# A change to a kernel

A Trainium2 kernel in Tile for eight cores. Each change is traced through the code before it is run; then its result is given, and at the end why.

## The inputs

From the reference program:

~~~python
kernel_name = 'mk_macaron_d1_jaxref_r4_6d1dfb'
~~~

The reference program's inputs, by name, type and shape, before any split over the cores:

~~~text
L0_attn_x: bfloat16 [4, 1024, 256]
L0_attn_proj_w: bfloat16 [2, 256, 1024]
L0_attn_proj_b: bfloat16 [2, 1024]
L0_attn_reto_w: bfloat16 [2, 256, 256]
L0_attn_reto_b: bfloat16 [2, 256]
L0_attn_ln1_g: bfloat16 [2, 256]
L0_attn_ln1_b: bfloat16 [2, 256]
L0_attn_ln2_g: bfloat16 [2, 256]
L0_attn_ln2_b: bfloat16 [2, 256]
L0_attn_ffn1_w: bfloat16 [2, 256, 1024]
L0_attn_ffn1_b: bfloat16 [2, 1024]
L0_attn_ffn2_w: bfloat16 [2, 1024, 256]
L0_attn_ffn2_b: bfloat16 [2, 256]
L0_attn_lnf_g: bfloat16 [256]
L0_attn_lnf_b: bfloat16 [256]
L0_ffn_router_w: bfloat16 [256, 16]
L0_ffn_router_bias: bfloat16 [16]
L0_ffn_expert_gate_w: bfloat16 [15, 256, 128]
L0_ffn_expert_up_w: bfloat16 [15, 256, 128]
L0_ffn_expert_down_w: bfloat16 [15, 128, 256]
L0_ffn_conv_w: bfloat16 [128, 256, 3]
L0_ffn_shared_up_w: bfloat16 [256, 128]
L0_ffn_shared_down_w: bfloat16 [128, 256]
~~~

## The kernel

This version passes the check below.

~~~python
import numpy as np
import concourse.bass as bass
import concourse.tile as tile
from concourse import mybir
from concourse.libnrt import PhysicalAddress, get_dma_mask_from_physical, logical_to_physical_core_id
F32 = mybir.dt.float32
BF = mybir.dt.bfloat16
F16 = mybir.dt.float16
ACT = mybir.ActivationFunctionType
ALU = mybir.AluOpType
AX = mybir.AxisListType
EPS = 1e-5
NE = 15
T = 256
NB = 3
DVE_EVERY = 2
AHEAD = 200
GROUP = [list(range(8))]
def input_shard_spec():
    return {"L0_attn_x": (("core_a", "core_b"), None, None)}
def _consts():
    head = np.arange(256) // 16
    gam = 1.0 - 2.0 ** (-5.0 - head.astype(np.float64))
    n = np.arange(T)
    def chan(a):
        return a.reshape(2, 128, -1).transpose(1, 0, 2).reshape(128, -1)
    gq = chan(gam[:, None] ** (n[None, :] - 128.0))
    gk = chan(gam[:, None] ** (128.0 - n[None, :]))
    g = np.concatenate([gq, gk], 1).astype(np.float32)
    p = np.arange(128)
    blk = (p[:, None] // 16 == p[None, :] // 16).astype(np.float64)
    pm = ((p[:, None] % 32) // 16 == (np.arange(32)[None, :] // 16)).astype(np.float64)
    ev = ((p // 16) % 2 == 0).astype(np.float64)[:, None]
    f = np.concatenate([ev, 1 - ev, pm, blk], 1).astype(np.float32)
    sel = np.zeros((16, NE, 128))
    for e in range(NE):
        sel[e, e, :] = 1.0
    sel = sel.reshape(16, NE * 128).astype(np.float16)
    r = np.zeros((2, 128, 12), np.float32)
    g256 = chan((gam ** 256)[:, None])
    for par in range(2):
        r[par, :, 0:2] = g256 if par else 0.0
        r[par, :, 2:4] = g256 ** 3 if par else g256
        r[par, :, 4:6] = g256 ** 2
        r[par, :, 6:8] = g256 if par else 0.0
        r[par, :, 8] = par
        r[par, :, 9] = 1 - par
        r[par, :, 10] = par
        r[par, :, 11] = 1.0
        r[par, 0:2, 11] = par
    return g, f, sel, r.reshape(2 * 128, 12)
def kernel(tc, ins, outs):
    nc = tc.nc
    g_np, f_np, s_np, r_np = _consts()
    g_d = nc.inline_tensor(g_np, name="c_g")
    f_d = nc.inline_tensor(f_np, name="c_f")
    s_d = nc.inline_tensor(s_np, name="c_s")
    r_d = nc.inline_tensor(r_np, name="c_r")
    x_d = ins["L0_attn_x"][0]
    out = outs[0]
    with (
        tc.sbuf_pool(name="const", bufs=1) as cp,
        tc.sbuf_pool(name="wts", bufs=1) as wp,
        tc.sbuf_pool(name="act", bufs=1) as ap,
        tc.sbuf_pool(name="work", bufs=3) as wk,
        tc.sbuf_pool(name="small", bufs=3) as sm,
        tc.psum_pool(name="ps", bufs=4) as ps,
    ):
        body = tc.block(name="body", schedule_with_timeline_sim=True)
        body.__enter__()
        vpid = nc.vector.partition_id()
        partner = (vpid // 2) * 2 + (1 - vpid % 2)
        dum = cp.tile([1, 2], F32, name="dum")
        nc.vector.memset(dum[:], 0.0)
        nc.scalar.activation(dum[:], dum[:], ACT.Silu)
        xb = [ap.tile([128, 2, 256], BF, name=f"xb{s}") for s in range(2)]
        xq = ap.tile([128, 2, 2, 256], BF, name="xq", tag="gathered1_B")
        nc.sync.dma_start(xq[:], x_d[0:2 * T, :].rearrange("(q t p) d -> p q t d", p=128, t=2))
        cf = cp.tile([128, f_np.shape[1]], F32, name="cf")
        nhalf = cp.tile([128, 4], F32, name="nhalf")[:]
        nc.gpsimd.memset(nhalf, -0.5)
        def on_diagonal(dt, name, op=ALU.is_equal):
            t = cp.tile([128, 128], dt, name=name)
            nc.gpsimd.memset(t[:], 1.0)
            nc.gpsimd.affine_select(t[:], t[:], pattern=[[1, 128]], compare_op=op, fill=0.0, base=0, channel_multiplier=-1)
            return t[:]
        ident32 = on_diagonal(F32, "ident32")
        ident = on_diagonal(F16, "ident")
        par = nc.sync.partition_id() % 2
        rw = wp.tile([128, 2, 16], BF, name="rw")
        nc.scalar.dma_start(rw[:], ins["L0_ffn_router_w"][:, :].rearrange("(p j) e -> p j e", j=2))
        xh = ap.tile([4, 256], BF, name="xh")
        nc.vector.tensor_copy(xb[0][:], xq[:, bass.ds(vpid % 2, 1), :, :].rearrange("p q t d -> p (q t) d"))
        nc.scalar.dma_start(xh[0:2, :], x_d[T - 2:T, :])
        gw = wp.tile([128, NE, 2, 128], BF, name="gw")
        uw = wp.tile([128, NE, 2, 128], BF, name="uw")
        dw = wp.tile([128, NE, 256], BF, name="dw")
        def load_experts(e0, e1):
            es = slice(e0, e1)
            nc.sync.dma_start(gw[:, es], ins["L0_ffn_expert_gate_w"][es].rearrange("e (p j) i -> p e j i", j=2))
            nc.sync.dma_start(uw[:, es], ins["L0_ffn_expert_up_w"][es].rearrange("e (p j) i -> p e j i", j=2))
            nc.sync.dma_start(dw[:, es], ins["L0_ffn_expert_down_w"][es].rearrange("e i h -> i e h"))
        load_experts(0, 2)
        rb = wp.tile([128, 16], BF, name="rb")
        nc.scalar.dma_start(rb[:], ins["L0_ffn_router_bias"][:].partition_broadcast(128))
        sel = cp.tile([16, NE, 128], F16, name="sel")
        nc.scalar.dma_start(sel[:], s_d[:, :].rearrange("p (e m) -> p e m", m=128))
        load_experts(2, 4)
        nc.sync.dma_start(xb[1][:], x_d[bass.ds(par * T + 2 * T, T), :].rearrange("(t p) d -> p t d", p=128))
        nc.sync.dma_start(xh[2:4, :], x_d[bass.ds(par * T + 2 * T - 2, 2), :])
        load_experts(4, 7)
        load_experts(7, 11)
        load_experts(11, 15)
        fac = cp.tile([128, 12], F32, name="fac")
        nc.sync.dma_start(fac[:], r_d[bass.ds(par * 128, 128), :])
        cw = ap.tile([128, 768], BF, name="cw", tag="gathered0_B")
        nc.sync.dma_start(cw[:], ins["L0_ffn_conv_w"][:, :, :].rearrange("i h k -> i (h k)"))
        suw = wp.tile([128, 2, 128], BF, name="suw")
        nc.sync.dma_start(suw[:], ins["L0_ffn_shared_up_w"][:, :].rearrange("(p j) i -> p j i", j=2))
        sdw = wp.tile([128, 256], BF, name="sdw")
        nc.sync.dma_start(sdw[:], ins["L0_ffn_shared_down_w"][:, :])
        ev = cf[:, 0:1]
        od = cf[:, 1:2]
        pmask = cf[:, 2:34]
        blk = cf[:, 34:162]
        vec = cp.tile([52, 128], BF, name="vec")
        row = 0
        vrow = {}
        for nm in ("ln1_g", "ln1_b", "ln2_g", "ln2_b"):
            nc.sync.dma_start(vec[row:row + 4, :], ins["L0_attn_" + nm][:, :].rearrange("l (j p) -> (l j) p", p=128))
            vrow[nm] = row
            row += 4
        for nm in ("proj_b", "ffn1_b"):
            nc.sync.dma_start(vec[row:row + 16, :], ins["L0_attn_" + nm][:, :].rearrange("l (j p) -> (l j) p", p=128))
            vrow[nm] = row
            row += 16
        nvec = row
        gg = cp.tile([128, 2, 2, T], F32, name="gg")
        nc.sync.dma_start(gg[:], g_d[:, :].rearrange("p (a j n) -> p a j n", a=2, j=2))
        nc.sync.dma_start(cf[:], f_d[:, :])
        pw, ow, f1w, f2w = [], [], [], []
        frow = cp.tile([128, 2 * 256], BF, name="frow")
        nc.vector.memset(frow[:], 0.0)
        for l in range(2):
            t = wp.tile([128, 2, 1024], BF, name=f"pw{l}")
            nc.sync.dma_start(t[:], ins["L0_attn_proj_w"][l].rearrange("(j p) n -> p j n", p=128))
            pw.append(t)
            nc.sync.dma_start(frow[0:1, l * 256:l * 256 + 256], ins["L0_attn_proj_b"][l:l + 1, 512:768])
            t = wp.tile([128, 2, 256], BF, name=f"ow{l}")
            nc.sync.dma_start(t[:], ins["L0_attn_reto_w"][l].rearrange("(j p) n -> p j n", p=128))
            ow.append(t)
            t = wp.tile([128, 2, 1024], BF, name=f"f1w{l}")
            nc.sync.dma_start(t[:], ins["L0_attn_ffn1_w"][l].rearrange("(j p) n -> p j n", p=128))
            f1w.append(t)
            t = wp.tile([128, 8, 256], BF, name=f"f2w{l}")
            nc.sync.dma_start(t[:], ins["L0_attn_ffn2_w"][l].rearrange("(j p) n -> p j n", p=128))
            f2w.append(t)
        obias = cp.tile([128, 4, 256], BF, name="obias")
        for l in range(2):
            nc.sync.dma_start(obias[:, 2 * l], ins["L0_attn_reto_b"][l:l + 1, :].rearrange("o d -> (o d)").partition_broadcast(128))
            nc.sync.dma_start(obias[:, 2 * l + 1], ins["L0_attn_ffn2_b"][l:l + 1, :].rearrange("o d -> (o d)").partition_broadcast(128))
        lnf = cp.tile([128, 2, 256], BF, name="lnf")
        nc.sync.dma_start(lnf[:, 0], ins["L0_attn_lnf_g"][:].partition_broadcast(128))
        nc.sync.dma_start(lnf[:, 1], ins["L0_attn_lnf_b"][:].partition_broadcast(128))
        identb = on_diagonal(BF, "identb")
        caus = on_diagonal(F16, "caus", ALU.is_ge)
        ones = cp.tile([128, 128], BF, name="ones")
        nc.vector.memset(ones[:], 0.0)
        nc.vector.memset(ones[0:1, :], 1.0)
        vpads = []
        for s in range(2):
            v = ap.tile([128, 2, 8, 64], F16, name=f"vpad{s}")
            nc.vector.memset(v[:], 0.0)
            vpads.append(v)
        cwT = wp.tile([128, 3, 2, 128], BF, name="cwT")
        vecT = cp.tile([128, nvec], F32, name="vecT")
        hbx = cp.tile([128, 16], F32, name="hbx")
        def prep_conv():
            for k in range(3):
                for j in range(2):
                    pt = ps.tile([128, 8, 128], BF, name="ptc", tag="accB", bufs=1)[:, 0]
                    nc.tensor.transpose(pt, cw[:].rearrange("p (h s) -> p h s", s=6)[:, :, j * 3 + k], identb)
                    nc.scalar.copy(cwT[:, k, j], pt)
        def prep_vec():
            pv0 = ps.tile([128, 1024], BF, name="pv0", tag="accB", bufs=1)[:, 0:nvec]
            nc.tensor.transpose(pv0, vec[:nvec, :], identb[0:nvec, 0:nvec])
            nc.vector.tensor_copy(vecT[:], pv0)
            nc.vector.tensor_scalar(hbx[:], vecT[:, vrow["proj_b"]:vrow["proj_b"] + 16], 0.5, None, op0=ALU.mult)
        def behind(inst, lead):
            tc.add_manual_dep(inst.ins, lead.ins.name, mybir.DependencyInfo(mybir.DependencyClass.NoSync, mybir.DependencyReason.DATA), reason="issue order")
        table = {"now": "silu", "silu": [], "gelu": []}
        def in_turn(kind, inst):
            if kind != table["now"]:
                table["now"] = kind
                table[kind] = []
            other = table["gelu" if kind == "silu" else "silu"]
            for o in other:
                behind(inst, o)
            table[kind].append(inst)
        def col(nm, i):
            return vecT[:, vrow[nm] + i:vrow[nm] + i + 1]
        hb = {}
        tal = {}
        own = {}
        def ahead(f):
            def g(*a, **k):
                with tc.high_priority(offset=AHEAD):
                    return f(*a, **k)
            return g
        class Stream:
            def __init__(self, s):
                self.s = s
                self.n = "AB"[s]
                self.x1 = self.at([128, 2, 256], F32, "x1")
                self.y = self.at([128, 2, 256], F32, "y")
            def at(self, shape, dt, name):
                return ap.tile(shape, dt, name=f"{name}_{self.n}", tag=f"{name}_{self.n}")
            def st(self, shape, dt, name, bufs=2):
                return sm.tile(shape, dt, name=f"{name}_{self.n}", tag=f"{name}_{self.n}", bufs=bufs)
            @ahead
            def stats(self, src, twice=False):
                mv = self.st([128, 2, 2], F32, "mv")
                n = 4 if twice else 2
                rs = self.st([128, 4], F32, "rs")[:, 0:n]
                ve = self.st([128, 4], F32, "ve")[:, 0:n]
                for t in range(2):
                    st = self.st([128, 6], F32, "bst", 4)
                    nc.vector.bn_stats(st[:], src[:, t])
                    nc.vector.bn_aggr(mv[:, t], st[:])
                nc.vector.tensor_scalar(ve[:, 0:2], mv[:, :, 1], EPS, None, op0=ALU.add)
                if twice:
                    nc.vector.tensor_scalar(ve[:, 2:4], mv[:, :, 1], 1.0 + EPS, EPS * EPS, op0=ALU.mult, op1=ALU.add)
                self.last_pow = nc.gpsimd.tensor_tensor(rs, ve, nhalf[:, 0:n], op=ALU.pow)
                return mv, rs
            @ahead
            def normalise(self, dst, src, mv, rs):
                nm = self.st([128, 2], F32, "nm")
                nc.vector.scalar_tensor_tensor(nm[:], mv[:, :, 0], -1.0, rs, op0=ALU.mult, op1=ALU.mult)
                nc.vector.tensor_scalar(dst[:, 0], src[:, 0], mv[:, 0, 0:1], rs[:, 0:1], op0=ALU.subtract, op1=ALU.mult)
                nc.scalar.activation(dst[:, 1], src[:, 1], ACT.Identity, bias=nm[:, 1:2], scale=rs[:, 1:2])
            @ahead
            def to_channels(self, xn, dst, g, b):
                pt = ps.tile([128, 2, 2, T], F16, name="pt", tag="acc" + self.n, bufs=1)
                for t in range(2):
                    for j in range(2):
                        nc.tensor.transpose(pt[:, 0, j, t * 128:(t + 1) * 128], xn[:, t, j * 128:(j + 1) * 128], ident)
                nc.scalar.activation(dst[:, 0], pt[:, 0, 0], ACT.Identity, bias=b(0), scale=g(0))
                nc.vector.tensor_scalar(dst[:, 1], pt[:, 0, 1], g(1), b(1), op0=ALU.mult, op1=ALU.add)
            @ahead
            def moe_in(self, xsrc, first):
                mv, rs = self.stats(xsrc)
                self.xn = xn = self.at([128, 2, 256], F32, "xn")
                if first and self.s == 0:
                    for t in range(2):
                        nc.vector.tensor_scalar(xn[:, t], xsrc[:, t], mv[:, t, 0:1], rs[:, t:t + 1], op0=ALU.subtract, op1=ALU.mult)
                else:
                    self.normalise(xn, xsrc, mv, rs)
                self.xnT = xnT = self.at([128, 2, 2 + T], F16, "xnT")
                self.xnL = xnL = self.at([128, 2, T], BF, "xnL")
                pt = ps.tile([128, 2, T], F32, name="ptf", tag="acc" + self.n, bufs=1)
                for t in range(2):
                    for j in range(2):
                        nc.tensor.transpose(pt[:, j, t * 128:(t + 1) * 128], xn[:, t].rearrange("p (c j) -> p c j", j=2)[:, :, j], ident32)
                nc.scalar.copy(xnT[:, :, 2:2 + T], pt[:])
                nc.vector.tensor_tensor(xnL[:], pt[:], xnT[:, :, 2:2 + T], op=ALU.subtract)
            def halo_send(self):
                hin = self.st([128, 4], F16, "hin", 1)
                nc.gpsimd.tensor_copy(hin[:].rearrange("p (j k) -> p j k", j=2), self.xnT[:, :, T:T + 2])
                hall = self.at([128, 8, 4], F16, "hall")
                with tc.collective(replica_groups=GROUP, shared_outs=[hall[:]], sems=1, stream=self.n) as cc:
                    (rv,) = cc.sems
                    inc = cc.remote_dma_broadcast_einops(hall[:], hin[:], remote_sem=rv, repeat="R p f -> S p R f")
                    cc.wait_inc(rv, inc, acquire=[hall[:]])
                hb[self.s] = hall
            def halo_recv(self):
                dst = self.xnT[:, :, 0:2]
                def slot(k):
                    return hb[k][:, bass.ds(partner, 1), :].rearrange("p r (j k) -> p (r j) k", j=2)
                if self.s == 0:
                    nc.vector.tensor_scalar(dst, slot(0), fac[:, 8:9], None, op0=ALU.mult)
                else:
                    ht = self.st([128, 2, 2], F32, "ht", 1)
                    nc.vector.tensor_scalar(ht[:], slot(0), fac[:, 9:10], None, op0=ALU.mult)
                    nc.vector.scalar_tensor_tensor(dst, slot(1), fac[:, 10:11], ht[:], op0=ALU.mult, op1=ALU.add)
            @ahead
            def router(self):
                lg_ps = ps.tile([128, 16, 2, 16], F32, name="lg_ps", tag="acc" + self.n, bufs=1)[:, 0]
                for t in range(2):
                    for j in range(2):
                        ts = slice(t * 128, (t + 1) * 128)
                        for k, xs in enumerate((self.xnT[:, j, 2 + t * 128:2 + (t + 1) * 128], self.xnL[:, j, ts])):
                            mm = nc.tensor.matmul(lg_ps[:, t], xs, rw[:, j], start=(t + j + k == 0), stop=(j + k == 2), skip_group_check=True)
                            if t + j + k == 0:
                                lead = mm
                            else:
                                behind(mm, lead)
                st = self.st
                lg = st([128, 2, 16], F32, "lg", 1)
                nc.vector.tensor_tensor(lg[:], lg_ps[:], rb[:].unsqueeze(1).to_broadcast([128, 2, 16]), op=ALU.add)
                m8 = st([128, 2, 8], F32, "m8", 1)
                for t in range(2):
                    nc.vector.max(m8[:, t], lg[:, t])
                ex = st([128, 2, 16], F32, "ex", 1)
                nc.vector.tensor_tensor(ex[:], lg[:], m8[:, :, 0:1].to_broadcast([128, 2, 16]), op=ALU.subtract)
                nc.scalar.activation(ex[:], ex[:], ACT.Tanh, scale=0.5)
                dn = st([128, 2, 16], F32, "dn", 1)
                nc.vector.tensor_scalar(dn[:], ex[:], -1.0, 1.0, op0=ALU.mult, op1=ALU.add)
                nc.vector.reciprocal(dn[:], dn[:])
                self.msk = msk = st([128, 2, 16], F32, "msk", 1)
                nc.vector.tensor_tensor(msk[:], lg[:], m8[:, :, 1:2].to_broadcast([128, 2, 16]), op=ALU.is_ge)
                zz = st([128, 2], F32, "zz", 1)
                nc.vector.tensor_reduce(zz[:], dn[:], axis=AX.X, op=ALU.add)
                nc.vector.tensor_scalar(zz[:], zz[:], 8.0, 1e-6, op0=ALU.subtract, op1=ALU.mult)
                nc.vector.scalar_tensor_tensor(msk[:].rearrange("p a b -> p (a b)"), dn[:].rearrange("p a b -> p (a b)"), 0.5, msk[:].rearrange("p a b -> p (a b)"), op0=ALU.subtract, op1=ALU.mult)
                s12 = st([128, 2], F32, "s12", 1)
                nc.vector.tensor_reduce(s12[:], msk[:], axis=AX.X, op=ALU.add)
                nc.vector.tensor_tensor(s12[:], zz[:], s12[:], op=ALU.add)
                nc.vector.reciprocal(s12[:], s12[:])
                nc.vector.tensor_tensor(msk[:], msk[:], s12[:].unsqueeze(2).to_broadcast([128, 2, 16]), op=ALU.mult)
                ct_ps = ps.tile([16, 2, T], F32, name="ct_ps", tag="acc" + self.n, bufs=1)[:, 0]
                for t in range(2):
                    nc.tensor.transpose(ct_ps[:, t * 128:(t + 1) * 128], msk[:, t], ident32)
                self.cT = ct = self.at([16, T], F16, "cT")
                nc.vector.tensor_copy(ct[:], ct_ps)
                if self.pe_bc < 8:
                    dr = tc.dram_tile([16, T], F16, name=f"ctd_{self.n}_{self.first}")
                    nc.sync.dma_start(dr[:], ct[:])
                    self.bc = self.at([128, NE + 1, T], F16, "big")
                    for e0 in range(0, NE, 5):
                        self.last_bc = nc.sync.dma_start(self.bc[:, e0:e0 + 5], dr[e0:e0 + 5, :].rearrange("e n -> (e n)").partition_broadcast(128).rearrange("p (e n) -> p e n", e=5))
            def gate_up(self, q):
                xnT = self.xnT
                gp = ps.tile([128, 2, T], F32, name="gp", tag=self.tag(), bufs=NB)
                up = ps.tile([128, 2, T], F32, name="up", tag=self.tag(), bufs=NB)
                for i in range(2):
                    e = 2 * q + i
                    if e < NE:
                        for j in range(2):
                            nc.tensor.matmul(gp[:, i], gw[:, e, j], xnT[:, j, 2:2 + T], start=(j == 0), stop=(j == 1), skip_group_check=True)
                        for j in range(2):
                            nc.tensor.matmul(up[:, i], uw[:, e, j], xnT[:, j, 2:2 + T], start=(j == 0), stop=(j == 1), skip_group_check=True)
                    else:
                        for m in range(6):
                            k, j = m // 2, m % 2
                            nc.tensor.matmul(gp[:, i], cwT[:, k, j], xnT[:, j, k:k + T], start=(m == 0), stop=(m == 5), skip_group_check=True)
                        for j in range(2):
                            nc.tensor.matmul(up[:, i], suw[:, j], xnT[:, j, 2:2 + T], start=(j == 0), stop=(j == 1), skip_group_check=True)
                sg = wk.tile([128, 2, T], self.sdt, name="sg", tag="sg" + self.n, bufs=2)
                in_turn("silu", nc.scalar.activation(sg[:], gp[:], ACT.Silu))
                h1 = wk.tile([128, 2, T], self.mdt, name="h1", tag="h1" + self.n, bufs=4 if self.s == 0 else 7)
                if self.s == 0 and not self.first:
                    uc = wk.tile([128, 2, T], F16, name="uc", tag="uc", bufs=2)
                    nc.scalar.copy(uc[:], up[:])
                    up = uc
                nc.vector.tensor_tensor(h1[:], up[:], sg[:], op=ALU.mult)
                return h1
            def down(self, q, h1, late=False):
                h2 = wk.tile([128, 2, T], F16, name="h2", tag="h2" + self.n)
                full = 2 * q + 1 < NE
                if q < self.pe_bc:
                    bc = ps.tile([128, 2, T], F32, name="bc", tag=self.tag(), bufs=NB)
                    for i in range(2 if full else 1):
                        nc.tensor.matmul(bc[:, i], sel[:, 2 * q + i], self.cT[:], start=True, stop=True, skip_group_check=True)
                else:
                    bc = self.bc[:, 2 * q:2 * q + 2]
                if full:
                    eng = nc.gpsimd if q in self.pool_q else nc.vector
                    eng.tensor_tensor(h2[:], bc[:, :], h1[:], op=ALU.mult)
                else:
                    nc.vector.tensor_tensor(h2[:, 0], bc[:, 0], h1[:, 0], op=ALU.mult)
                    nc.vector.tensor_copy(h2[:, 1], h1[:, 1])
                if late:
                    return h2
                for t in range(2):
                    self.add_up(q, h2, t)
            def add_up(self, q, h2, t):
                for i in range(2):
                    e = 2 * q + i
                    mm = nc.tensor.matmul(self.acc[:, t], h2[:, i, t * 128:(t + 1) * 128], dw[:, e] if e < NE else sdw[:], start=(e == 0 and t == 0), stop=(e == NE), skip_group_check=True)
                    if e == 0 and t == 0:
                        self.lead = mm
                    else:
                        behind(mm, self.lead)
            def residual(self, res):
                hc = self.st([128, 2], F32, "hc", 1)
                nc.gpsimd.tensor_scalar(hc[:], self.msk[:, :, 15], 0.5, None, op0=ALU.mult)
                self.r = r = self.at([128, 2, 256], F32, "r")
                for t in range(2):
                    nc.scalar.activation(r[:, t], self.xn[:, t], ACT.Identity, scale=hc[:, t:t + 1])
                    nc.gpsimd.tensor_tensor(r[:, t], r[:, t], res[:, t], op=ALU.add)
            def moe_out(self, dst):
                for t in range(2):
                    nc.vector.scalar_tensor_tensor(dst[:, t], self.acc[:, t], 0.5, self.r[:, t], op0=ALU.mult, op1=ALU.add)
            def tag(self):
                self.turn += 1
                alone = self.both and (self.first or not alive[0])
                return "mm" + ("AB"[self.turn % 2] if alone else self.n)
            def moe(self, xsrc, dst, first, pe_bc, mid=None):
                self.pe_bc = pe_bc
                self.first = first
                self.mdt = F16
                self.sdt = F32 if first else F16
                self.turn = 0
                self.pool_q = (1, 3, 5) if first and self.s == 1 else ()
                self.both = (self.s == 0) == first
                if not (first and self.s == 1):
                    self.moe_in(xsrc, first)
                if not first:
                    self.halo_send()
                yield
                h1s = {}
                self.router()
                self.acc = ps.tile([128, 2, 256], F32, name="acc", tag="acc" + self.n, bufs=1)
                for q in range(3):
                    h1s[q] = self.gate_up(q)
                    yield
                for q in range(3, 8):
                    if q == 5:
                        self.residual(xsrc)
                    if q == 3 and mid:
                        mid()
                    if q == 7 and not first:
                        self.halo_recv()
                    h1s[q] = self.gate_up(q)
                    self.down(q - 3, h1s[q - 3])
                    yield
                if dst is None:
                    h2s = {}
                    for q in range(5, 8):
                        h2s[q] = self.down(q, h1s[q], late=True)
                    for t in range(2):
                        for q in range(5, 8):
                            self.add_up(q, h2s[q], t)
                        nc.vector.scalar_tensor_tensor(self.ob[t][:], self.acc[:, t], 0.5, self.r[:, t], op0=ALU.mult, op1=ALU.add)
                    return
                for q in range(5, 8):
                    self.down(q, h1s[q])
                    yield
                self.moe_out(dst)
            def biased(self, i, at):
                yb = self.at([128, 2, 256], F32, "yb")
                for t in range(2):
                    behind(nc.gpsimd.tensor_tensor(yb[:, t], self.y[:, t], obias[:, i], op=ALU.add), at)
                return yb
            def attn(self, l):
                s, at, st, y = self.s, self.at, self.st, self.y
                lnx = at([128, 2, 256], F16, "lnx")
                lnT = at([128, 2, T], F16, "lnT")
                if l == 0:
                    mv, rs = self.stats(self.x1, twice=True)
                    self.normalise(lnx, self.x1, mv, rs[:, 2:4])
                    for t in range(2):
                        nc.vector.tensor_scalar(y[:, t], self.x1[:, t], mv[:, t, 0:1], rs[:, t:t + 1], op0=ALU.subtract, op1=ALU.mult)
                else:
                    mv, rs = self.stats(y)
                    self.normalise(lnx, y, mv, rs)
                rb_at = self.last_pow
                self.to_channels(lnx, lnT, lambda j: col("ln1_g", 2 * l + j), lambda j: col("ln1_b", 2 * l + j))
                yield
                kT = at([128, 2, T], F16, "kT")
                qT = at([128, 2, T], F16, "qT")
                qeo = at([128, 2, 2, T], F16, "qeo")
                ktok = at([128, 2, 256], F16, "ktok")
                gate = at([128, 2, T], F16, "gate")
                vpad = vpads[s]
                def projT(m0):
                    pp = ps.tile([128, 2, T], F32, name="pp", tag="mm" + self.n, bufs=NB)
                    for i in range(2):
                        for j in range(2):
                            nc.tensor.matmul(pp[:, i], pw[l][:, j, (m0 + i) * 128:(m0 + i + 1) * 128], lnT[:, j], start=(j == 0), stop=(j == 1), skip_group_check=True)
                    return pp
                pp = projT(2)
                for j in range(2):
                    nc.vector.scalar_tensor_tensor(kT[:, j], pp[:, j], col("proj_b", 8 * l + 2 + j), gg[:, 1, j], op0=ALU.add, op1=ALU.mult)
                pvv = ps.tile([128, 2, 256], F32, name="pvv", tag="mm" + self.n, bufs=NB)
                for t in range(2):
                    for j in range(2):
                        nc.tensor.matmul(pvv[:, t], lnT[:, j, t * 128:(t + 1) * 128], pw[l][:, j, 512:768], start=(j == 0), stop=False, skip_group_check=True)
                    nc.tensor.matmul(pvv[:, t], ones[:], frow[:, l * 256:l * 256 + 256], start=False, stop=True, skip_group_check=True)
                for t in range(2):
                    vsrc = pvv[:, t].rearrange("p (a i d) -> p a i d", a=8, i=2)
                    for i in range(2):
                        nc.scalar.copy(vpad[:, t, :, i * 48:i * 48 + 16], vsrc[:, :, i])
                pt = ps.tile([128, 2, 2, 256], F16, name="ptk", tag="acc" + self.n, bufs=1)[:, 0]
                for t in range(2):
                    for j in range(2):
                        nc.tensor.transpose(pt[:, t, j * 128:(j + 1) * 128], kT[:, j, t * 128:(t + 1) * 128], ident)
                nc.vector.tensor_copy(ktok[:], pt)
                us = ps.tile([128, 4, 2, 2, 32], F32, name="us", tag="acc" + self.n, bufs=1)[:, 0]
                lead = [None] * 4
                for t in range(2):
                    for u in range(t, 2):
                        for j in range(2):
                            for g in range(4):
                                cs = slice(j * 128 + g * 32, j * 128 + g * 32 + 32)
                                vv = vpad[:, t, j * 4 + g].rearrange("p (i d) -> p i d", i=4)[:, 0::3, :]
                                mm = nc.tensor.matmul(us[g * 32:(g + 1) * 32, u, j], ktok[:, t, cs], vv, start=lead[g] is None, stop=True, skip_group_check=True)
                                if lead[g] is None:
                                    lead[g] = mm
                                else:
                                    behind(mm, lead[g])
                rst = at([128, 2, 2, 32], F32, f"rst{l}")
                nc.vector.tensor_tensor(rst[:].rearrange("p t j c -> p (t j) c"), us.rearrange("p t j c -> p (t j) c"), pmask.unsqueeze(1).to_broadcast([128, 4, 32]), op=ALU.mult)
                own[l, s] = rst
                tall = at([128, 8, 64], F32, f"tall{l}")
                with tc.collective(replica_groups=GROUP, shared_outs=[tall[:]], sems=1, stream=self.n) as cc:
                    (rv,) = cc.sems
                    inc = cc.remote_dma_broadcast_einops(tall[:], rst[:, 1].rearrange("p a b -> p (a b)"), remote_sem=rv, repeat="R p f -> S p R f")
                    cc.wait_inc(rv, inc, acquire=[tall[:]])
                tal[l, s] = tall
                yield
                pp = projT(0)
                for j in range(2):
                    nc.vector.scalar_tensor_tensor(qT[:, j], pp[:, j], col("proj_b", 8 * l + j), gg[:, 0, j], op0=ALU.add, op1=ALU.mult)
                nc.vector.tensor_scalar(qeo[:, :, 0], qT[:], ev, None, op0=ALU.mult)
                nc.vector.tensor_scalar(qeo[:, :, 1], qT[:], od, None, op0=ALU.mult)
                def expand(src, name):
                    dst = at([128, 2, 128], F16, name)
                    for j in range(2):
                        nc.vector.tensor_tensor(dst[:, j].rearrange("p (a c) -> p a c", a=4), src[:, j:j + 1].to_broadcast([128, 4, 32]), blk.rearrange("p (a c) -> p a c", a=4), op=ALU.mult)
                    return dst
                ublk = expand(rst[:, 0], "ublk")
                yield
                ret = ps.tile([128, 2, T], F32, name="ret", tag="acc" + self.n, bufs=1)
                first = nc.tensor.matmul(ret[:, 0, 128:256], ublk[:, 0], qT[:, 0, 128:256], start=True, stop=False, skip_group_check=True)
                behind(nc.tensor.matmul(ret[:, 1, 128:256], ublk[:, 1], qT[:, 1, 128:256], start=False, stop=False, skip_group_check=True), first)
                for c in range(2):
                    yield
                    cs = slice(c * 128, (c + 1) * 128)
                    ssb = []
                    for g in range(4):
                        sp = ps.tile([128, 2, 2, 128], F32, name="sp", tag="mm" + self.n, bufs=NB)
                        gs = slice(g * 32, (g + 1) * 32)
                        for j in range(2):
                            last_sp = nc.tensor.matmul(sp[:, j], kT[gs, j, cs], qeo[gs, j, :, cs], start=(j == 0), stop=True, skip_group_check=True)
                        sb = wk.tile([128, 4, 128], F16, name="sb", tag="sb" + self.n, bufs=5)
                        if g % DVE_EVERY == 0:
                            nc.vector.tensor_tensor(sb[:], sp[:].rearrange("p a b n -> p (a b) n"), caus.unsqueeze(1).to_broadcast([128, 4, 128]), op=ALU.mult)
                        else:
                            nc.scalar.copy(sb[:], sp[:].rearrange("p a b n -> p (a b) n"))
                            nc.gpsimd.affine_select(sb[:], sb[:], pattern=[[0, 4], [1, 128]], compare_op=ALU.is_ge, fill=0.0, base=0, channel_multiplier=-1)
                        ssb.append(sb)
                    for g in range(4):
                        for j in range(2):
                            for v in range(2):
                                mm = nc.tensor.matmul(ret[g * 32:(g + 1) * 32, j, cs], vpad[:, c, j * 4 + g, v * 32:(v + 1) * 32], ssb[g][:, j * 2 + v], start=False, stop=False, skip_group_check=True)
                                behind(mm, first)
                                behind(mm, last_sp)
                yield
                pp = projT(6)
                xo = wk.tile([128, 2, T], F32, name="xo", tag="xo" + self.n, bufs=1)
                th = wk.tile([128, 2, T], F32, name="th", tag="th" + self.n, bufs=1)
                for j in range(2):
                    hb_j = hbx[:, 8 * l + 6 + j:8 * l + 7 + j]
                    nc.scalar.activation(th[:, j], pp[:, j], ACT.Tanh, bias=hb_j, scale=0.5)
                    nc.scalar.activation(xo[:, j], pp[:, j], ACT.Identity, bias=hb_j, scale=0.5)
                nc.vector.scalar_tensor_tensor(gate[:], th[:], 1.0, xo[:], op0=ALU.add, op1=ALU.mult)
                yield
                sin = st([128, 2, 32], F32, "sin", 1)
                def slot(k):
                    return tal[l, k][:, bass.ds(partner, 1), :].rearrange("p r f -> p (r f)")
                for j in range(2):
                    js = slice(j * 32, (j + 1) * 32)
                    if s == 0:
                        nc.vector.tensor_scalar(sin[:, j], slot(0)[:, js], fac[:, j:j + 1], None, op0=ALU.mult)
                    else:
                        nc.vector.tensor_scalar(sin[:, j], own[l, 0][:, 1, j], fac[:, 4 + j:5 + j], None, op0=ALU.mult)
                        nc.vector.scalar_tensor_tensor(sin[:, j], slot(0)[:, js], fac[:, 2 + j:3 + j], sin[:, j], op0=ALU.mult, op1=ALU.add)
                        nc.vector.scalar_tensor_tensor(sin[:, j], slot(1)[:, js], fac[:, 6 + j:7 + j], sin[:, j], op0=ALU.mult, op1=ALU.add)
                tblk = expand(sin, "tblk")
                for j in range(2):
                    behind(nc.tensor.matmul(ret[:, j], tblk[:, j], qT[:, j], start=False, stop=True, skip_group_check=True), first)
                yield
                retg = at([128, 2, T], F16, "retg")
                nc.vector.tensor_tensor(retg[:], ret[:], gate[:], op=ALU.mult)
                yb = self.biased(2 * l, rb_at)
                po = ps.tile([128, 2, 256], F32, name="po", tag="mm" + self.n, bufs=NB)
                for t in range(2):
                    for j in range(2):
                        nc.tensor.matmul(po[:, t], retg[:, j, t * 128:(t + 1) * 128], ow[l][:, j], start=(j == 0), stop=(j == 1), skip_group_check=True)
                for t in range(2):
                    nc.vector.tensor_tensor(y[:, t], yb[:, t], po[:, t], op=ALU.add)
                yield
                mv, rs = self.stats(y)
                lnx2 = at([128, 2, 256], F16, "lnx")
                self.normalise(lnx2, y, mv, rs)
                lnT2 = at([128, 2, T], F16, "lnT")
                self.to_channels(lnx2, lnT2, lambda j: col("ln2_g", 2 * l + j), lambda j: col("ln2_b", 2 * l + j))
                yield
                hT = at([128, 8, T], F16, "big")
                for m in range(0, 8, 2):
                    pp = ps.tile([128, 2, T], F32, name="pf", tag="mm" + self.n, bufs=NB)
                    for i in range(2):
                        for j in range(2):
                            nc.tensor.matmul(pp[:, i], f1w[l][:, j, (m + i) * 128:(m + i + 1) * 128], lnT2[:, j], start=(j == 0), stop=(j == 1), skip_group_check=True)
                    for i in range(2):
                        in_turn("gelu", nc.scalar.activation(hT[:, m + i], pp[:, i], ACT.Gelu, bias=col("ffn1_b", 8 * l + m + i)))
                yield
                yb = self.biased(2 * l + 1, self.last_pow)
                po = ps.tile([128, 2, 256], F32, name="po2", tag="acc" + self.n, bufs=1)
                for m in range(8):
                    for t in range(2):
                        mm = nc.tensor.matmul(po[:, t], hT[:, m, t * 128:(t + 1) * 128], f2w[l][:, m], start=(m == 0 and t == 0), stop=(m == 7), skip_group_check=True)
                        if m == 0 and t == 0:
                            lead = mm
                        else:
                            behind(mm, lead)
                with tc.high_priority(offset=AHEAD):
                    for t in range(2):
                        nc.vector.tensor_tensor(y[:, t], yb[:, t], po[:, t], op=ALU.add)
            @ahead
            def final_ln(self):
                x1, y = self.x1, self.y
                for t in range(2):
                    nc.gpsimd.tensor_tensor(x1[:, t], x1[:, t], lnf[:, 1], op=ALU.add)
                mv, rs = self.stats(y)
                z = self.at([128, 2, 256], F32, "xn")
                for t in range(2):
                    nc.vector.scalar_tensor_tensor(z[:, t], y[:, t], mv[:, t, 0:1], lnf[:, 0], op0=ALU.subtract, op1=ALU.mult)
                for t in range(2):
                    nc.vector.scalar_tensor_tensor(x1[:, t], z[:, t], rs[:, t:t + 1], x1[:, t], op0=ALU.mult, op1=ALU.add)
            def send_out(self):
                s = self.s
                every = self.at([128, 8, 512], BF, "big")
                with tc.collective(replica_groups=GROUP, shared_outs=[every[:]], sems=1, stream=self.n) as cc:
                    (rv,) = cc.sems
                    inc = cc.remote_dma_broadcast_einops(every[:], self.ob[:].rearrange("p t d -> p (t d)"), remote_sem=rv, repeat="R p f -> S p R f")
                    cc.wait_inc(rv, inc, acquire=[every[:]])
                for b in range(4):
                    eng = nc.sync if b % 2 == 0 else nc.scalar
                    st_ = eng.dma_start(
                        out[b, s * 512:(s + 1) * 512, :].rearrange("(h p) d -> p h d", p=128),
                        every[:, 2 * b:2 * b + 2].rearrange("p r (t d) -> p (r t) d", t=2),
                    )
                    if s == 0 and eng is nc.sync:
                        behind(st_, B.last_bc)
        A, B = Stream(0), Stream(1)
        alive = [True, True]
        def halos():
            st = sm.tile([4, 6], F32, name="hst", bufs=1)
            mv = sm.tile([4, 2], F32, name="hmv", bufs=1)
            nc.vector.bn_stats(st[:], xh[:])
            nc.vector.bn_aggr(mv[:], st[:])
            rs = sm.tile([4, 2], F32, name="hrs", bufs=1)
            nc.gpsimd.tensor_scalar(rs[:, 0:1], mv[:, 1:2], EPS, None, op0=ALU.add)
            nc.gpsimd.tensor_tensor(rs[:, 1:2], rs[:, 0:1], nhalf[0:4, 0:1], op=ALU.pow)
            nc.gpsimd.tensor_tensor(rs[:, 1:2], rs[:, 1:2], fac[0:4, 11:12], op=ALU.mult)
            xhn = sm.tile([4, 256], F16, name="xhn", bufs=1)
            nc.vector.tensor_scalar(xhn[:], xh[:], mv[:, 0:1], rs[:, 1:2], op0=ALU.subtract, op1=ALU.mult)
            pt = ps.tile([128, 128, 2, 4], F16, name="pth", tag="accB", bufs=1)[:, 0]
            for j in range(2):
                nc.tensor.transpose(pt[:, j], xhn[:].rearrange("p (c j) -> p c j", j=2)[:, :, j], ident[0:4, 0:4])
            nc.vector.tensor_copy(A.xnT[:, :, 0:2], pt[:, :, 0:2])
            nc.vector.tensor_copy(B.xnT[:, :, 0:2], pt[:, :, 2:4])
        def mid():
            B.moe_in(xb[1], True)
            halos()
            prep_conv()
            prep_vec()
        A.ob = A.at([128, 2, 256], BF, "ob")
        B.ob = [B.at([128, 256], BF, f"ob{t}") for t in range(2)]
        gathered = [B.at([128, 8, 256], BF, f"gathered{t}") for t in range(2)]
        def run(S):
            s = S.s
            yield from S.moe(xb[s], S.x1, True, 8 if s == 0 else 0, mid if s == 0 else None)
            for l in range(2):
                yield from S.attn(l)
            if s == 0:
                for t in range(2):
                    behind(nc.gpsimd.memset(gathered[t][:], 0.0), A.last_pow)
            S.final_ln()
            yield from S.moe(S.x1, S.ob[:] if s == 0 else None, False, 0 if s == 0 else 2)
            if s == 0:
                S.send_out()
        gens = [run(A), run(B)]
        steps = [0, 0]
        def step(i):
            if alive[i]:
                alive[i] = next(gens[i], "end") != "end"
                steps[i] += 1
        def until(i, n):
            while alive[i] and steps[i] < n:
                step(i)
        until(0, 7)
        while steps[0] < 35:
            step(0)
            step(1)
        until(1, 34)
        until(0, 35)
        while any(alive):
            step(0)
            step(1)
        body.__exit__(None, None, None)
        with tc.collective(replica_groups=GROUP, shared_outs=[g[:] for g in gathered], sems=2, stream="B") as cc:
            for arm in tc.SwitchCoreId([mybir.EngineType.Pool], n=512):
                rank = arm.logical % 8
                phys = [logical_to_physical_core_id(arm.logical - rank + r, arm.node_id_4) for r in range(8)]
                masks = [get_dma_mask_from_physical(p, phys[0]) for p in phys]
                to = PhysicalAddress.from_phys(phys[0], node_id=arm.node_id_4)
                if rank:
                    for t in range(2):
                        cc.remote_dma(gathered[t][:, rank], B.ob[t][:], remote_sem=cc.sems[t], pid=to.pnc, routing_id=to.rid, dma_engine_mask=masks[rank])
                else:
                    cc.wait_entry_barrier(synchronizes=[g[:] for g in gathered])
                    for t in range(2):
                        cc.wait_inc(cc.sems[t], sum(bin(m).count("1") for m in masks[1:]), acquire=[gathered[t][:]])
        def rows(b0, b1, h0, h1, t):
            o = out[b0:b1, 512:1024, :].rearrange("b (h t p) d -> p b h t d", h=2, t=2)
            return o[:, :, h0:h1, t]
        for t in range(2):
            nc.scalar.dma_start(out=rows(0, 1, 0, 1, t)[:, 0, 0], in_=B.ob[t][:])
        for t in range(2):
            g = gathered[t][:].rearrange("p (b h) d -> p b h d", h=2)
            nc.scalar.dma_start(out=rows(0, 1, 1, 2, t)[:, 0, 0], in_=g[:, 0, 1])
            for b in range(1, 4):
                nc.sync.dma_start(out=rows(b, b + 1, 0, 2, t)[:, 0], in_=g[:, b])
~~~

## The check

Each version is built for the chip and then run in the instruction-level simulator with its race detector on. The run must end, and the outputs must be finite and agree with the reference within bounds. A version can fail by a data race, a semaphore race, a deadlock, NaN or inf, wrong values, a read of memory that it has not written, or a refusal by the build. The simulator fills memory that was never written with NaN and refuses most reads of bytes that still belong to an earlier tile. Tile gives a tile its slot at its first write; tiles of one tag take their slots in the order in which the code first writes them, while other ready work may be reordered; a deadlock over slots is found when the kernel is built.

## Change 1, to the kernel above

~~~diff
--- before.py
+++ after.py
@@ -347,7 +347,8 @@
                             nc.tensor.matmul(up[:, i], suw[:, j], xnT[:, j, 2:2 + T], start=(j == 0), stop=(j == 1), skip_group_check=True)
                 sg = wk.tile([128, 2, T], self.sdt, name="sg", tag="sg" + self.n, bufs=2)
                 in_turn("silu", nc.scalar.activation(sg[:], gp[:], ACT.Silu))
-                h1 = wk.tile([128, 2, T], self.mdt, name="h1", tag="h1" + self.n, bufs=4 if self.s == 0 else 7)
+                dee = self.s == 1 and not self.first and 4 <= q < 7
+                h1 = wk.tile([128, 2, T], self.mdt, name="h1", tag="h1Z" if dee else "h1" + self.n, bufs=3 if dee else 4)
                 if self.s == 0 and not self.first:
                     uc = wk.tile([128, 2, T], F16, name="uc", tag="uc", bufs=2)
                     nc.scalar.copy(uc[:], up[:])
@@ -355,7 +356,7 @@
                 nc.vector.tensor_tensor(h1[:], up[:], sg[:], op=ALU.mult)
                 return h1
             def down(self, q, h1, late=False):
-                h2 = wk.tile([128, 2, T], F16, name="h2", tag="h2" + self.n)
+                h2 = wk.tile([128, 2, T], F16, name="h2", tag="h2" + self.n, bufs=5 if self.s else 3)
                 full = 2 * q + 1 < NE
                 if q < self.pe_bc:
                     bc = ps.tile([128, 2, T], F32, name="bc", tag=self.tag(), bufs=NB)
@@ -411,10 +412,11 @@
                 h1s = {}
                 self.router()
                 self.acc = ps.tile([128, 2, 256], F32, name="acc", tag="acc" + self.n, bufs=1)
-                for q in range(3):
+                late = 5 if dst is None else 3
+                for q in range(late):
                     h1s[q] = self.gate_up(q)
                     yield
-                for q in range(3, 8):
+                for q in range(late, 8):
                     if q == 5:
                         self.residual(xsrc)
                     if q == 3 and mid:
@@ -422,18 +424,18 @@
                     if q == 7 and not first:
                         self.halo_recv()
                     h1s[q] = self.gate_up(q)
-                    self.down(q - 3, h1s[q - 3])
+                    self.down(q - late, h1s[q - late])
                     yield
                 if dst is None:
                     h2s = {}
-                    for q in range(5, 8):
+                    for q in range(8 - late, 8):
                         h2s[q] = self.down(q, h1s[q], late=True)
                     for t in range(2):
-                        for q in range(5, 8):
+                        for q in range(8 - late, 8):
                             self.add_up(q, h2s[q], t)
                         nc.vector.scalar_tensor_tensor(self.ob[t][:], self.acc[:, t], 0.5, self.r[:, t], op0=ALU.mult, op1=ALU.add)
                     return
-                for q in range(5, 8):
+                for q in range(8 - late, 8):
                     self.down(q, h1s[q])
                     yield
                 self.moe_out(dst)
@@ -669,7 +671,7 @@
                 for t in range(2):
                     behind(nc.gpsimd.memset(gathered[t][:], 0.0), A.last_pow)
             S.final_ln()
-            yield from S.moe(S.x1, S.ob[:] if s == 0 else None, False, 0 if s == 0 else 2)
+            yield from S.moe(S.x1, S.ob[:] if s == 0 else None, False, 0 if s == 0 else 4)
             if s == 0:
                 S.send_out()
         gens = [run(A), run(B)]
~~~

### Trace

1. Hunks in order.
 - `gate_up`: stream B's second MoE puts `h1` for q = 4, 5, 6 under a new tag `h1Z` with 3 slots. Tag `h1B` falls from 7 slots to 4; `h1A` keeps 4.
 - `down`: tag `h2B` goes from the pool's 3 slots to 5; `h2A` stays at 3.
 - `moe` prologue: `late` is 5 when `dst is None` (B's second MoE only), otherwise 3. The main loop is `range(late, 8)`.
 - Main loop: `self.down(q - late, h1s[q - late])`.
 - Tails: both start at `8 - late`.
 - `run`: B's second MoE passes `pe_bc` 4 in place of 2, so q = 2 and 3 take their routing weights from a PSUM matmul.

2. Which calls see `late == 5`? The first MoE passes `S.x1` for both streams, and A's second passes `S.ob[:]`. Only B's second passes None. With `late == 3` the three loops reduce to `range(3)`, `range(3, 8)`, `q - 3` and `range(5, 8)`, exactly the old text.

3. Is every q brought down once in B's second MoE? The prologue makes h1 for 0..4. The loop does gate_up(5), down(0); gate_up(6), down(1); gate_up(7), down(2). The tail is `range(3, 8)`: 3, 4, 5, 6, 7. Eight in all, none repeated. `h1s[q]` exists for each.

4. Do the conditions inside the loop still fire? `q == 5` calls `residual` on the first trip, `q == 7` calls `halo_recv` on the last, before gate_up(7), whose conv matmuls read `xnT[:, j, k:k + T]`. `q == 3 and mid` would be skipped by a loop that starts at 5, but `mid` is passed only for A's first MoE, where the loop starts at 3. `self.r` is written by the q = 5 call and read only in the tail.

5. Do the step counts of the driver move? B's second MoE yields 1 + 5 + 3 = 9; before it was 1 + 3 + 5 = 9. `until(1, 34)` and `until(0, 35)` therefore meet the same places. `B.last_bc` is set in `router` under `self.pe_bc < 8`; 0 and 4 both satisfy it, so A's `send_out` finds it.

6. Can the 4 slots of `h1B` lock in B's first MoE? h1 for 0, 1, 2, 3 fill them. h1(4) needs a free slot, and the last reader of h1(0) is the product in down(0), written in the code just after gate_up(3). For h1(5) down(1) frees another at the latest, and so on; for h1(7) down(3). Each wait points at something earlier in code. down(0) there waits for `self.bc` by DMA, which depends on the router alone, not on a later h1. No cycle.

7. And in the second MoE? q = 0..3 take `h1B`; q = 4, 5, 6 take the three `h1Z` slots, each first used; q = 7 takes `h1B` again and needs h1(0) released. h1(0)'s reader is down(0), traced in the q = 5 trip, two gate_ups earlier. h1(4..6) live until the tail and nobody else uses `h1Z`. h1(0) in turn waits on the first MoE's tiles, long finished in code order. Each tag always names one slot count: `h1B` 4, `h1Z` 3.

8. Tag `h2B`: the tail keeps h2 for 3, 4, 5, 6, 7 alive together, because for t = 0 all five are read and for t = 1 read again. With three slots that would stall for ever, since h2(6) would wait on an `add_up` traced after it. With `bufs=5 if self.s else 3`, down(0..2) have their `add_up` calls inside `down`, so their slots return, and five suffice. The old first-MoE h2 tiles are also all consumed by earlier `add_up` calls.

9. The accumulator. `self.acc` is first written by add_up(0) with `start=(e == 0 and t == 0)`; the bank-wide clear happens once. Every later matmul carries `behind(mm, self.lead)`, so none lands before the clear. The Trainium skill's PSUM page says `first_mm` clears a whole bank's bits, and t = 1, e = 0 then finds clear bits and overwrites, as intended. In the tail t = 0 runs q 3..7, is evacuated, then t = 1 runs on the same tile; the evacuation of `acc[:, 0]` and matmuls into `acc[:, 1]` touch one bank, and Tile serialises same-bank accesses of two engines. The sums are complete: 0..2 for both t earlier, 3..7 here; e = 15 (`sdw`) is last.

10. The new PSUM broadcasts for q = 2, 3. `sel[:, 2 * q + i]` with i in 0..1 gives e = 4..7, inside NE = 15. Operands: `sel` slice [16, 128] F16, `self.cT` [16, 256] F16, output [128, 256] F32; two halves are 2 KiB, one bank. The second `start=True` clears bits only and the first half's data stands. The product reads `bc` from PSUM and `h1` from SBUF: one PSUM input on VectorE, and `pool_q` is empty when not first, so GPSIMD is never handed PSUM. `cT` is written in `router` before any `down`. For q = 4..6 `self.bc[:, 2q:2q+2]` covers 8..13, and q = 7 reads only `bc[:, 0]`, entry 14; all come from the three five-row DMAs, and entry 15 is not read.

11. Could these extra PSUM tiles lock the `mm` tags? A bc tile takes a slot at its matmul and leaves at the h2 product. In the tail, down(3) takes one after gp and up of q = 7; those are released by silu and by h1(7), which needs only down(0). h2(3) takes a free slot. With three slots per tag, or alternating tags once A has ended, all waits go backwards. The `in_turn` edges also go from a later activation to earlier ones only. Banks: 3 + 3 + 1 + 1 = 8, unchanged.

12. Space. h1 slots were 4 + 7 = 11 and are 4 + 4 + 3 = 11. h2B grows by two of 1024 B. Summed per partition, with small tiles padded to 32 B: const 14880; wts 52320; act 89792 (two streams at 36448, plus 16896); work 8192 sg + 11264 h1 + 2048 uc + 8192 h2 + 10240 sb + 8192 xo/th = 48128; small about 3360. The total is about 208480 B against about 208 KiB. It fits, by about 4.2 KiB, unless the builder reserves something unseen.

13. Values: the PE broadcast multiplies F16 weights by 1.0 into fp32, so it carries the same weights as the DMA copy. The order of sums over experts per column stays rising in e by code.

14. Weighing: no count is off, and the slot numbers match the deeper delay exactly (4 + 3 for h1, 5 for h2). The riskiest new access is h1(7) on the slot of h1(0), closed by `self.down(q - late, h1s[q - late])` at q = 5; next is the five held h2 tiles, closed by `bufs=5 if self.s else 3`. Remaining doubt is the narrow space margin and an unseen scheduler order. A pass is expected.

Verdict before the run: it passes the check (chance of passing: 90 in 100).

### Result

The version passed the check.

## Why change 1 passed

A near version deadlocked:

~~~text
concourse.bass_interp.DeadlockException: Deadlock detected!
Tile h2_2445 (needed by I-2446, InstTensorTensor from kernel.py::368) is waiting for a slot of tag 'h2B' of pool 'work' (bufs=3); all of that tag's slots are held by h2_2439, h2_2441, h2_2443.
If the tiles on a line above must be live at the same time, raise bufs= for their tag or give some of them another tag.
Core 0, ins I-2448, InstTensorTensor from kernel.py::370 deadlocked waiting for instruction I-2446, InstTensorTensor from kernel.py::368 to start in instruction I-2448
[cut]
~~~

From that version to this one:

~~~diff
--- before.py
+++ after.py
@@ -348,5 +348,6 @@
                 sg = wk.tile([128, 2, T], self.sdt, name="sg", tag="sg" + self.n, bufs=2)
                 in_turn("silu", nc.scalar.activation(sg[:], gp[:], ACT.Silu))
-                h1 = wk.tile([128, 2, T], self.mdt, name="h1", tag="h1" + self.n, bufs=4 if self.s == 0 else 7)
+                dee = self.s == 1 and not self.first and 4 <= q < 7
+                h1 = wk.tile([128, 2, T], self.mdt, name="h1", tag="h1Z" if dee else "h1" + self.n, bufs=3 if dee else 4)
                 if self.s == 0 and not self.first:
                     uc = wk.tile([128, 2, T], F16, name="uc", tag="uc", bufs=2)
@@ -356,5 +357,5 @@
                 return h1
             def down(self, q, h1, late=False):
-                h2 = wk.tile([128, 2, T], F16, name="h2", tag="h2" + self.n)
+                h2 = wk.tile([128, 2, T], F16, name="h2", tag="h2" + self.n, bufs=5 if self.s else 3)
                 full = 2 * q + 1 < NE
                 if q < self.pe_bc:
@@ -671,5 +672,5 @@
                     behind(nc.gpsimd.memset(gathered[t][:], 0.0), A.last_pow)
             S.final_ln()
-            yield from S.moe(S.x1, S.ob[:] if s == 0 else None, False, 0 if s == 0 else 2)
+            yield from S.moe(S.x1, S.ob[:] if s == 0 else None, False, 0 if s == 0 else 4)
             if s == 0:
                 S.send_out()
~~~

The change holds the tail of B's second MoE open longer. With `late` at 5, `for q in range(8 - late, 8)` makes five h2 tiles, q = 3 to 7, before any `add_up` reads them, and the `t` loop reads all five twice. That is where it could most easily break. `bufs=5 if self.s else 3` gives each tile a slot.

The near version already has `late` but leaves `h2B` at the pool's `bufs=3`. Its message says `h2_2445` waits while `h2_2439`, `h2_2441` and `h2_2443` hold every slot. Those are q = 6 waiting on q = 3, 4 and 5: counted from the diff's hunk header, line 368 is the full product and line 370 the half-tile product of q = 7, later on the same engine, and the numbers leave one instruction per tile, as only the `late` calls do. A slot returns only after the t = 1 `add_up`, which follows a t = 0 pass that needs h2(6) and h2(7). So nothing frees it.

The rule, from the message, is that tiles live together under one tag need as many slots. In the earlier passing kernel the tail held q = 5, 6 and 7, exactly three.

The h1 split and `pe_bc` 4 do not touch that cycle; no run with the five h2 slots alone is shown. The h1 slots also suffice: q = 7 reuses the `h1B` slot that down(0) frees.

On a chip. No chip run of this version is shown, and a pass in the simulator leaves that open.

The trace in hindsight. The forecast was right. Step 8 decided it: five h2 tiles alive, and "With three slots that would stall for ever, since h2(6) would wait on an `add_up` traced after it", which is what the near version's message reports.

One false step: 11, "h1(7), which needs only down(0)". Its slot needs only that; the product also reads `up` and `sg` of q = 7, and the conv matmuls behind `sg` need the halo columns. All are earlier in the code, so the finding stands.

The result settles the space doubt of step 12, whose sum left about 4,300 bytes and an unseen reserve open, and the scheduler-order doubt of step 14 for this build.

To carry over. When a change defers more consumers behind a loop that makes all their tiles first, count the tiles alive before the first release and compare that with `bufs` of each tag, h2 as well as h1.
